# A change to a kernel

A Trainium2 kernel in Tile for eight cores. Each change is traced through the code before it is run; then its result is given, and at the end why.

## The inputs

From the reference program:

~~~python
kernel_name = 'mk_vit_tower_postln_d1_tok_img256_r4_887709'
~~~

The reference program's inputs, by name, type and shape, before any split over the cores:

~~~text
x: bfloat16 [4, 64, 128, 64]
L0_tok_W: bfloat16 [64, 1152]
L0_attn_Wq: bfloat16 [64, 64]
L0_attn_bq: bfloat16 [64]
L0_attn_Wk: bfloat16 [64, 64]
L0_attn_bk: bfloat16 [64]
L0_attn_Wv: bfloat16 [64, 64]
L0_attn_bv: bfloat16 [64]
L0_ffn_Wq_pk: bfloat16 [64, 512]
L0_ffn_pk_keys: bfloat16 [2, 64, 8, 32]
L0_ffn_Wq: bfloat16 [64, 512]
L0_ffn_keys_table: bfloat16 [32768, 64]
L0_ffn_values_table: bfloat16 [32768, 64]
L0_ffn_Wo: bfloat16 [512, 64]
~~~

## The kernel

This version passes the check below.

~~~python
import numpy as np
import ml_dtypes
import concourse.bass as bass
from concourse import mybir
DT = mybir.dt
A = mybir.AluOpType
AF = mybir.ActivationFunctionType
AX = mybir.AxisListType
F32, F16, BF = DT.float32, DT.float16, DT.bfloat16
NEG = -1e30
EPS_SEL = 2.0 ** -10
CUT = 40.0
ALL = ("core_a", "core_b", "hbm")
RG = [list(range(8))]
def input_shard_spec():
    return {
        "x": (("core_a", "core_b"), None, None, None),
        "L0_ffn_pk_keys": (None, None, ALL, None),
        "L0_ffn_Wq": (None, ALL),
        "L0_ffn_keys_table": (ALL, None),
        "L0_ffn_values_table": (ALL, None),
        "L0_ffn_Wo": (ALL, None),
    }
def _consts():
    k = np.arange(9)[:, None]
    p = np.arange(16)[None]
    ang = 2 * np.pi * k * p / 16
    dft = np.concatenate([np.cos(ang), -np.sin(ang)]) / 4.0
    dft[np.abs(dft) < 1e-12] = 0.0
    i = np.arange(128)
    ident = np.eye(128, dtype=np.float32)
    m_qk = np.where(i[None, :] <= i[:, None], 0.0, NEG)
    m_kq = np.where(i[:, None] <= i[None, :], 0.0, NEG)
    sq = np.concatenate([ident, m_qk, m_kq], axis=1).astype(ml_dtypes.bfloat16)
    off = np.stack([np.full(128, NEG), np.zeros(128)]).astype(np.float32)
    return dft.astype(np.float16), sq, off
def kernel(tc, ins, outs):
    nc = tc.nc
    V, S, G, PE = nc.vector, nc.scalar, nc.gpsimd, nc.tensor
    dft_np, sq_np, off_np = _consts()
    dft_d = nc.inline_tensor(dft_np, name="c_dft")
    sq_d = nc.inline_tensor(sq_np, name="c_sq")
    off_d = nc.inline_tensor(off_np, name="c_off")
    pid = nc.partition_id()
    half = pid % 2
    from contextlib import ExitStack
    with ExitStack() as st:
        cp = st.enter_context(tc.tile_pool(name="const", bufs=1))
        wp = st.enter_context(tc.tile_pool(name="work", bufs=2))
        psx = st.enter_context(tc.tile_pool(name="psx", bufs=3, space=bass.MemoryType.PSUM))
        psm = st.enter_context(tc.tile_pool(name="psm", bufs=3, space=bass.MemoryType.PSUM))
        psk = st.enter_context(tc.tile_pool(name="psk", bufs=1, space=bass.MemoryType.PSUM))
        pso = st.enter_context(tc.tile_pool(name="pso", bufs=1, space=bass.MemoryType.PSUM))
        def ptile(name):
            return psm.tile([128, 512], F32, name=name, tag="m")
        xf = cp.tile([128, 72, 64], BF, name="xf")
        wtok = cp.tile([18, 64, 2, 64], BF, name="wtok")
        dft = cp.tile([18, 16], F16, name="dft")
        x = ins["x"]
        nc.sync.dma_start(out=wtok[:, :, 0, :], in_=ins["L0_tok_W"].rearrange("d (q c) -> q d c", c=64))
        nc.scalar.dma_start(out=dft[:], in_=dft_d[:, :])
        nc.sync.dma_start(out=xf[0:64, :, :], in_=x[0, :, 0:72, :])
        nc.sync.dma_start(out=xf[64:128, 0:64, :], in_=x[0, :, 64:128, :])
        sq = cp.tile([128, 384], BF, name="sq")
        nc.scalar.dma_start(out=sq[:], in_=sq_d[:, :])
        ident, m_qk, m_kq = sq[:, 0:128], sq[:, 128:256], sq[:, 256:384]
        wqa = cp.tile([128, 64], BF, name="wqa")
        wka = cp.tile([128, 64], BF, name="wka")
        wva = cp.tile([128, 65], BF, name="wva")
        for t in (wqa, wka, wva):
            V.memset(t[:], 0.0)
        V.memset(wva[64:65, 64:65], 1.0)
        for t, w, b in ((wqa, "Wq", "bq"), (wka, "Wk", "bk"), (wva, "Wv", "bv")):
            nc.scalar.dma_start(out=t[0:64, 0:64], in_=ins["L0_attn_" + w][:, :])
        for t, w, b in ((wqa, "Wq", "bq"), (wka, "Wk", "bk"), (wva, "Wv", "bv")):
            nc.sync.dma_start(out=t[64:65, 0:64], in_=ins["L0_attn_" + b][:].unsqueeze(0))
        kin = cp.tile([128, 64], BF, name="kin")
        V.memset(kin[:], 0.0)
        for p in range(2):
            nc.sync.dma_start(out=kin[64 * p:64 * p + 64, 32 * p:32 * p + 32],
                              in_=ins["L0_ffn_pk_keys"][p, :, 0, :])
        offv = cp.tile([128, 1], F32, name="offv")
        nc.sync.dma_start(out=offv[:], in_=off_d[bass.ds(half, 1), :].rearrange("a p -> p a"))
        wx = cp.tile([64, 128], BF, name="wx")
        for p in range(2):
            nc.sync.dma_start(out=wx[:, p * 32:p * 32 + 32],
                              in_=ins["L0_ffn_Wq_pk"][:, bass.ds(pid * 32 + p * 256, 32)])
        nc.sync.dma_start(out=wx[:, 64:128], in_=ins["L0_ffn_Wq"][:, :])
        wo = cp.tile([128, 64], BF, name="wo")
        V.memset(wo[64:128, :], 0.0)
        nc.sync.dma_start(out=wo[0:64, :], in_=ins["L0_ffn_Wo"][:, :])
        tab = cp.tile([128, 32, 128], BF, name="tab")
        nc.sync.dma_start(out=tab[:, :, 0:64], in_=ins["L0_ffn_values_table"].rearrange("(c p) d -> p c d", p=128))
        nc.sync.dma_start(out=tab[:, :, 64:128], in_=ins["L0_ffn_keys_table"].rearrange("(c p) d -> p c d", p=128))
        wz = cp.tile([128, 512], BF, name="wz")
        V.memset(wz[:], 0.0)
        ones = cp.tile([128, 128], BF, name="ones")
        V.memset(ones[:], 1.0)
        act0 = cp.tile([128, 1], F32, name="act0")
        S.activation(act0[:], wz[:, 0:1], AF.Exp)
        ps_w = ptile("ps_w")
        for i in range(16):
            PE.matmul(ps_w[:], wz[:, 0:128], wz[:], start=True, stop=True)
        h0s = cp.tile([128, 1024], F16, name="h0s")
        V.memset(h0s[64:128, :], 0.0)
        V.memset(h0s[64:65, :], 1.0)
        q1 = cp.tile([128, 512], F16, name="q1")
        V.memset(q1[64:128, :], 0.0)
        k1 = cp.tile([128, 1024], F16, name="k1")
        V.memset(k1[64:128, :], 0.0)
        V.memset(k1[64:65, :], 1.0)
        neghalf = cp.tile([128, 4], F32, name="neghalf")
        G.memset(neghalf[:], -0.5)
        kaug = cp.tile([128, 64, 64], BF, name="kaug")
        kaf = kaug[:].rearrange("q a b -> q (a b)")
        G.memset(kaf[64:128, :], 0.0)
        G.memset(kaf[64:66, :], 1.0)
        qg = [cp.tile([128, 512], F16, name=f"qg{i}") for i in range(3)]
        for t in qg:
            G.memset(t[64:128, :], 0.0)
        vt = [cp.tile([128, 512], BF, name=f"vt{i}") for i in range(2)]
        for t in vt:
            G.memset(t[64:128, :], 0.0)
        qa = cp.tile([128, 4096], F16, name="qa")
        kx = cp.tile([128, 4096], F16, name="kx")
        vwa = cp.tile([128, 32, 65], F16, name="vwa")
        ps_ma = psx.tile([128, 32, 16], F32, name="ps_ma", tag="x")
        ps_mb = psx.tile([128, 32, 16], F32, name="ps_mb", tag="x")
        for g in range(4):
            gs = slice(g * 16, g * 16 + 16)
            V.tensor_copy(wtok[:, gs, 1, :], wtok[:, gs, 0, :])
            for d in range(g * 16, g * 16 + 16):
                PE.matmul((ps_ma if d < 32 else ps_mb)[:, d % 32, :], wtok[:, d, :, :].rearrange("q u c -> q (u c)"), dft[:],
                          start=True, stop=True)
        m16 = cp.tile([128, 16, 64], F16, name="m16")
        S.copy(m16[:, :, 0:32], ps_ma[:].rearrange("q d p -> q p d"))
        V.tensor_copy(m16[:, :, 32:64], ps_mb[:].rearrange("q d p -> q p d"))
        V.tensor_copy(xf[64:128, 64:72, :], xf[64:128, 63:64, :].broadcast_to([64, 8, 64]))
        xv = xf[:].rearrange("q (n p) v -> q n p v", p=8)
        ps_l, ps_u = ptile("ps_l"), ptile("ps_u")
        for p in range(16):
            n0, pp = (0, p) if p < 8 else (1, p - 8)
            for u, ps in ((0, ps_l), (1, ps_u)):
                PE.matmul(ps[0:64, :], m16[64 * u:64 * u + 64, p, :],
                          xv[64 * u:64 * u + 64, n0:n0 + 8, pp, :].rearrange("q n v -> q v n"),
                          start=(p == 0), stop=(p == 15))
        h0v = h0s[0:64, :].rearrange("q (h v n) -> q h v n", h=2, n=16)
        for hf in range(2):
            vs = bass.ds(half * 32, 32) if hf == 0 else bass.ds(32 - half * 32, 32)
            for u, ps in ((0, ps_l), (1, ps_u)):
                src = ps[0:64, :].rearrange("q (v n) -> q v n", n=8)[:, vs, :]
                dst = h0v[:, hf, :, 8 * u:8 * u + 8]
                V.tensor_copy(dst, src)
        ps = ptile("ps_kt")
        PE.matmul(ps[0:64, 0:128], kin[:], ident, start=True, stop=True)
        kbd = cp.tile([128, 128], BF, name="kbd")
        G.memset(kbd[:], 0.0)
        S.copy(kbd[0:64, :], ps[0:64, 0:128])
        G.tensor_copy(kaug[0:32, :, :], kbd[0:32, 0:64].unsqueeze(1).broadcast_to([32, 64, 64]))
        G.tensor_copy(kaug[32:64, :, :], kbd[32:64, 64:128].unsqueeze(2).broadcast_to([32, 64, 64]))
        G.memset(qa[0:64, :], 0.0)
        G.memset(kx[0:64, :], 0.0)
        G.memset(kx[0:1, :], 1.0)
        G.memset(kx[32:33, :], 1.0)
        G.memset(vwa[:, :, 64:65], 1.0)
        ps = ptile("ps_q")
        PE.matmul(ps[0:64, :], wqa[:], h0s[:, 0:512], start=True, stop=True)
        S.mul(q1[0:64, :], ps[0:64, :], 0.125)
        for i in range(2):
            ps = psx.tile([128, 512], F32, name="ps_k", tag="x")
            PE.matmul(ps[0:64, :], wka[:], h0s[:, i * 512:i * 512 + 512], start=True, stop=True)
            (S.copy if i else V.tensor_copy)(k1[0:64, i * 512:i * 512 + 512], ps[0:64, :])
        v1 = cp.tile([128, 8, 65], F16, name="v1")
        h0t = cp.tile([128, 4, 64], F32, name="h0t")
        def to_row(nmx, row):
            ps = ptile("ps_row")
            p0 = 64 if row is None else 0
            for i in range(4):
                PE.matmul(ps[p0:p0 + 1, i * 128:i * 128 + 128], nmx[:, i:i + 1], ident, start=True, stop=True)
            return ps[p0:p0 + 1, :]
        mx = cp.tile([128, 4, 2], F32, name="mx1")
        for i in range(4):
            w = (i + 1) * 128
            ps = ptile("ps_s")
            PE.matmul(ps[:, w - 128:w], ident, m_qk, start=True, stop=True)
            PE.matmul(ps[:, 0:w], q1[:, i * 128:i * 128 + 128], k1[:, 0:w], start=False, stop=True, skip_group_check=True)
            V.tensor_reduce(mx[:, i, 0:1], ps[:, 0:w], axis=AX.X, op=A.max)
            ps = psx.tile([128, 512], F32, name="ps_s", tag="x")
            PE.matmul(ps[:], q1[:, i * 128:i * 128 + 128], k1[:, 512:1024], start=True, stop=True)
            V.tensor_reduce(mx[:, i, 1:2], ps[:], axis=AX.X, op=A.max)
        for g in range(2):
            ps = ptile("ps_v")
            pv = ps[:, 0:260].rearrange("q (a b) -> q a b", b=65)
            for i in range(4):
                t = g * 4 + i
                PE.matmul(pv[:, i, :], h0s[:, t * 128:t * 128 + 128], wva[:], start=True, stop=True)
            S.copy(v1[:, g * 4:g * 4 + 4, :], pv)
        ps = ptile("ps_h0t")
        ph = ps[:, 0:256].rearrange("q (a b) -> q a b", b=64)
        for i in range(4):
            PE.matmul(ph[:, i, :], h0s[0:64, i * 128:i * 128 + 128], ident[0:64, 0:64], start=True, stop=True)
        S.copy(h0t[:], ph)
        mxo = cp.tile([128, 4], F32, name="mxo1")
        V.scalar_tensor_tensor(out=mxo[:], in0=mx[:, :, 1], scalar=offv[:, 0:1], in1=mx[:, :, 0], op0=A.add, op1=A.max)
        nmx = cp.tile([128, 4], BF, name="nmx1")
        V.tensor_scalar(nmx[:], mxo[:], -1.0, None, A.mult)
        row = to_row(nmx, None)
        S.copy(q1[64:65, :], row)
        po = pso.tile([128, 4, 65], F32, name="po1", tag="o")
        pts = []
        def pv1(kb):
            lo, pt = pts[kb]
            for i in range(lo // 128, 4):
                PE.matmul(po[:, i, :], pt[:, i * 128:i * 128 + 128], v1[:, kb, :],
                          start=(kb == 0 and i == 0), stop=True, skip_group_check=True)
        for kb in range(8):
            lo = kb * 128 if kb < 4 else 0
            ps = ptile("ps_st")
            if kb < 4:
                PE.matmul(ps[:, lo:lo + 128], ident, m_kq, start=True, stop=True)
            PE.matmul(ps[:, lo:512], k1[:, kb * 128:kb * 128 + 128], q1[:, lo:512], start=(kb >= 4), stop=True, skip_group_check=True)
            pt = wp.tile([128, 512], F16, name="pt", tag="pt", bufs=4)
            S.activation(pt[:, lo:512], ps[:, lo:512], AF.Exp, bias=(0.0 if kb < 4 else offv[:, 0:1]))
            pts.append((lo, pt))
            if kb:
                pv1(kb - 1)
        pv1(7)
        def layernorm(z, out_of, n):
            st6 = wp.tile([128, 4, 6], F32, name="st6", tag="st6")
            mv = wp.tile([128, 4, 2], F32, name="mv", tag="mv")
            rstd = wp.tile([128, 4], F32, name="rstd", tag="rstd")
            for i in range(n):
                V.bn_stats(st6[:, i, :], z[:, i, :])
            for i in range(n):
                V.bn_aggr(mv[:, i, :], st6[:, i, :])
            V.tensor_scalar(rstd[:, 0:n], mv[:, 0:n, 1], 1e-5, None, A.add)
            G.tensor_tensor(out=rstd[:, 0:n], in0=rstd[:, 0:n], in1=neghalf[:, 0:n], op=A.pow)
            yield
            for i in range(n):
                V.tensor_scalar(out_of(i), z[:, i, :], mv[:, i, 0:1], rstd[:, i:i + 1], A.subtract, A.mult)
        rs = cp.tile([128, 4], F32, name="rs1")
        V.reciprocal(rs[:], po[:, :, 64])
        z1 = cp.tile([128, 4, 64], F32, name="z1")
        for i in range(4):
            V.scalar_tensor_tensor(out=z1[:, i, :], in0=po[:, i, 0:64], scalar=rs[:, i:i + 1], in1=h0t[:, i, :],
                                   op0=A.mult, op1=A.add)
        h16 = cp.tile([128, 4, 64], F16, name="h16")
        for _ in layernorm(z1[:], lambda i: h16[:, i, :], 4):
            pass
        ht = cp.tile([64, 512], F16, name="ht")
        ps = ptile("ps_ht")
        for i in range(4):
            PE.matmul(ps[0:64, i * 128:i * 128 + 128], h16[:, i, :], ident, start=True, stop=True)
        V.tensor_copy(ht[:], ps[0:64, :])
        hall = cp.tile([64, 8, 512], F16, name="hall")
        with tc.collective(replica_groups=RG, shared_outs=[hall[:]], sems=1) as cc:
            (recv,) = cc.sems
            cc.remote_dma_broadcast_einops(hall[:], ht[:], remote_sem=recv, repeat="R p f -> S p R f")
            cc.wait_inc(recv, 16, acquire=[hall[:]])
        wx_s = cp.tile([64, 128], BF, name="wx_s")
        V.tensor_copy(wx_s[:, 0:64], wx[:, 0:64])
        V.tensor_scalar(wx_s[:, 64:128], wx[:, 64:128], 0.125, None, A.mult)
        hres = cp.tile([64, 4, 128], F16, name="hres")
        V.tensor_copy(hres[:], hall[:].rearrange("q (g a) t -> q g (a t)", a=2)[:, :, bass.ds(pid * 128, 128)])
        part = cp.tile([128, 4, 512], F16, name="part")
        zbs, rzs = {}, {}
        crow = nc.dram_tensor("crow", [8, 8, 128], F16)
        zrow = nc.dram_tensor("zrow", [8, 4, 128], F32)
        def front(r, i0=0, n=4):
            qr = qg[r % 3]
            if i0 == 0:
                ps = ptile("ps_qp")
                PE.matmul(ps[:], wx_s[:], hall[:, r, :], start=True, stop=True)
                yield
                S.copy(qr[0:64, :], ps[0:64, :])
                S.copy(qa[64:128, r * 512:r * 512 + 512], ps[64:128, :])
                rzs[r] = wp.tile([128, 4], F32, name="rz", tag="rz", bufs=4)
                yield
            ps = ptile("ps_s2")
            for i in range(n):
                c0 = (i0 + i) * 128
                PE.matmul(ps[:, i * 128:i * 128 + 128], qr[:, c0:c0 + 128], kbd[:], start=True, stop=True)
            yield
            sv = ps[:].rearrange("q (a b) -> q a b", b=128)
            if r > 0:
                ss = wp.tile([128, 4, 128], F32, name="ss", tag="ss")
                S.copy(ss[:], sv)
                sv = ss[:]
                yield
            t16 = wp.tile([128, 4, 2, 16], F32, name="t16", tag="t16")
            for i in range(n):
                src = [sv[:, i, p * 64:p * 64 + 64] for p in range(2)]
                s2 = [wp.tile([128, 64], F32, name="s2", tag="s2", bufs=8) for _ in range(2)]
                for p in range(2):
                    V.max(t16[:, i, p, 0:8], src[p])
                for p in range(2):
                    V.match_replace(s2[p][:], in_to_replace=t16[:, i, p, 0:8], in_values=src[p], imm_value=-3e38)
                for p in range(2):
                    V.max(t16[:, i, p, 8:16], s2[p][:])
                yield
            cand = wp.tile([128, 4, 50], F32, name="cand", tag="cand")
            off = 0
            for r0 in range(8):
                L = 16 // (r0 + 1)
                V.tensor_tensor(out=cand[:, 0:n, off:off + L], in0=t16[:, 0:n, 1, 0:L],
                                in1=t16[:, 0:n, 0, r0:r0 + 1].broadcast_to([128, n, L]), op=A.add)
                off += L
            V.tensor_tensor(out=cand[:, 0:n, off:off + 8], in0=t16[:, 0:n, 0, 8:16],
                            in1=t16[:, 0:n, 1, 0:1].broadcast_to([128, n, 8]), op=A.add)
            yield
            f16_ = wp.tile([128, 4, 16], F32, name="f16_", tag="f16_")
            for i in range(0, n, 2):
                c2 = [wp.tile([128, 50], F32, name="c2", tag="c2", bufs=4) for _ in range(2)]
                for k in range(2):
                    V.max(f16_[:, i + k, 0:8], cand[:, i + k, :])
                for k in range(2):
                    V.match_replace(c2[k][:], in_to_replace=f16_[:, i + k, 0:8], in_values=cand[:, i + k, :], imm_value=-3e38)
                for k in range(2):
                    V.max(f16_[:, i + k, 8:16], c2[k][:])
                yield
            cc_ = wp.tile([128, 4], F32, name="cc_", tag="cc_")
            chl = wp.tile([128, 2, 4], F16, name="chl", tag="chl")
            V.scalar_tensor_tensor(out=cc_[:, 0:n], in0=f16_[:, 0:n, 0], scalar=EPS_SEL - CUT, in1=f16_[:, 0:n, 15],
                                   op0=A.add, op1=A.max)
            V.tensor_scalar(cc_[:, 0:n], cc_[:, 0:n], -1.0, EPS_SEL, A.mult, A.add)
            V.tensor_copy(chl[:, 0, 0:n], cc_[:, 0:n])
            V.tensor_tensor(out=f16_[:, 0:n], in0=f16_[:, 0:n], in1=cc_[:, 0:n].unsqueeze(2).broadcast_to([128, n, 16]), op=A.add)
            V.tensor_tensor(out=chl[:, 1, 0:n], in0=cc_[:, 0:n], in1=chl[:, 0, 0:n], op=A.subtract)
            if r > 1:
                nc.sync.dma_start(out=crow[r].rearrange("a p -> p a"), in_=chl[:].rearrange("p h i -> p (h i)"))
                nc.sync.dma_start(out=qr[64:66, :], in_=crow[r].rearrange("(h i) p -> h (i p)", h=2))
            else:
                ps = ptile("ps_c")
                for i in range(n):
                    PE.matmul(ps[64:66, i * 128:i * 128 + 128], chl[:, :, i], ident, start=True, stop=True)
                yield
                S.copy(qr[64:66, i0 * 128:(i0 + n) * 128], ps[64:66, 0:n * 128])
            yield
            ez = wp.tile([128, 4, 16], BF, name="ez", tag="ez")
            S.activation(ez[:, 0:n], f16_[:, 0:n], AF.Exp)
            yield
            rz = rzs[r]
            V.tensor_reduce(rz[:, i0:i0 + n], ez[:, 0:n], axis=AX.X, op=A.add)
            V.reciprocal(rz[:, i0:i0 + n], rz[:, i0:i0 + n])
            nc.sync.dma_start(out=zrow[r, i0:i0 + n, :].rearrange("a p -> p a"), in_=rz[:, i0:i0 + n])
            if i0 + n == 4:
                zb = wp.tile([128, 512], F32, name="zb", tag="zb", bufs=3)
                nc.sync.dma_start(out=zb[:], in_=zrow[r].rearrange("a p -> (a p)").unsqueeze(0).broadcast_to([128, 512]))
                zbs[r] = zb
            yield
        def values(r):
            ps = ptile("ps_vw")
            pw = ps[:, 0:256].rearrange("q (a b) -> q a b", b=64)
            for i in range(4):
                PE.matmul(pw[:, i, :], vt[r % 2][:, i * 128:i * 128 + 128], wo[:], start=True, stop=True)
            yield
            V.tensor_tensor(out=vwa[:, r * 4:r * 4 + 4, 0:64], in0=pw,
                            in1=rzs.pop(r)[:].unsqueeze(2).broadcast_to([128, 4, 64]), op=A.mult)
            yield
        oas = {}
        def attn(r, kr):
            diag = kr == r
            k0, q0 = kr * 512, r * 512
            mx = wp.tile([128, 4], F32, name="mx", tag="mx")
            pend = []
            for i in range(4):
                q = qa[:, q0 + i * 128:q0 + i * 128 + 128]
                w = (i + 1) * 128 if diag else 512
                ps = ptile("ps_s")
                if diag:
                    PE.matmul(ps[:, w - 128:w], ident, m_qk, start=True, stop=True)
                PE.matmul(ps[:, 0:w], q, kx[:, k0:k0 + w], start=not diag, stop=True, skip_group_check=True)
                if pend:
                    V.tensor_reduce(*pend.pop(), axis=AX.X, op=A.max)
                pend.append((mx[:, i:i + 1], ps[:, 0:w]))
                yield
            V.tensor_reduce(*pend.pop(), axis=AX.X, op=A.max)
            nmx = wp.tile([128, 4], F16, name="nmx", tag="nmx")
            V.tensor_scalar(nmx[:], mx[:], -1.0, None, A.mult)
            yield
            p0 = 32 if diag else 0
            ps = ptile("ps_row")
            for i in range(4):
                PE.matmul(ps[p0:p0 + 1, i * 128:i * 128 + 128], nmx[:, i:i + 1], ident, start=True, stop=True)
            yield
            S.copy(qa[p0:p0 + 1, q0:q0 + 512], ps[p0:p0 + 1, :])
            merge = diag and r in oas
            if merge:
                fab = wp.tile([128, 2, 4], F32, name="fab", tag="fab")
                V.tensor_scalar(fab[:, 0, :], nmx[:], 0.0, None, A.min)
                V.tensor_scalar(fab[:, 1, :], nmx[:], 0.0, -1.0, A.max, A.mult)
            yield "gate"
            if merge:
                S.activation(fab[:], fab[:], AF.Exp)
            po = pso.tile([128, 4, 65], F32, name="po", tag="o")
            def pv():
                kb, lo, pt = pend.pop(0)
                for i in range(lo // 128, 4):
                    PE.matmul(po[:, i, :], pt[:, i * 128:i * 128 + 128], vwa[:, kr * 4 + kb, :],
                              start=(kb == 0 and i == 0), stop=True, skip_group_check=True)
            for kb in range(4):
                lo = kb * 128 if diag else 0
                ps = ptile("ps_st")
                if diag:
                    PE.matmul(ps[:, lo:lo + 128], ident, m_kq, start=True, stop=True)
                PE.matmul(ps[:, lo:512], kx[:, k0 + kb * 128:k0 + kb * 128 + 128], qa[:, q0 + lo:q0 + 512],
                          start=not diag, stop=True, skip_group_check=True)
                if pend:
                    pv()
                pt = wp.tile([128, 512], F16, name="pt", tag="pt", bufs=4)
                S.activation(pt[:, lo:512], ps[:, lo:512], AF.Exp)
                pend.append((kb, lo, pt))
                yield "st"
            pv()
            if merge:
                oa = oas.pop(r)
                V.tensor_tensor(out=oa[:], in0=oa[:], in1=fab[:, 0, :].unsqueeze(2).broadcast_to([128, 4, 65]), op=A.mult)
            yield "st"
            if not diag:
                oa = cp.tile([128, 4, 65], F32, name=f"oa{r}")
                V.tensor_copy(oa[:], po[:])
                oas[r] = oa
                yield
                return
            src = po
            if merge:
                src = wp.tile([128, 4, 65], F32, name="om", tag="om")
                V.tensor_tensor(out=src[:], in0=po[:], in1=fab[:, 1, :].unsqueeze(2).broadcast_to([128, 4, 65]), op=A.mult)
                V.tensor_tensor(out=src[:], in0=src[:], in1=oa[:], op=A.add)
            rs = wp.tile([128, 4], F32, name="rs", tag="rs")
            V.reciprocal(rs[:], src[:, :, 64])
            V.tensor_tensor(out=part[:, r // 2, (r % 2) * 256:(r % 2) * 256 + 256].rearrange("q (a b) -> q a b", b=64),
                            in0=src[:, :, 0:64], in1=rs[:].unsqueeze(2).broadcast_to([128, 4, 64]), op=A.mult)
            if r % 2:
                exchs.append(exchange(r // 2))
            yield
        def exchange(g):
            prc = wp.tile([128, 8, 64], F16, name="prc", tag="prc")
            with tc.collective(replica_groups=RG, shared_outs=[prc[:]], sems=1) as cc:
                (recv,) = cc.sems
                cc.remote_dma_broadcast_einops(prc[:], part[:, g, :].rearrange("p (s f) -> p s f", f=64),
                                               remote_sem=recv, rearrange="R p S f -> S p R f")
                cc.wait_inc(recv, 16, acquire=[prc[:]])
            for _ in range(5):
                yield
            ps = ptile("ps_y")
            PE.matmul(ps[:, 0:64], hres[:, g, :], ident[0:64, 0:64], start=True, stop=False)
            for h in range(8):
                PE.matmul(ps[:, 0:64], ident, prc[:, h, :], start=False, stop=(h == 7))
            yield
            y = wp.tile([128, 64], BF, name="y", tag="y")
            for _ in layernorm(ps[:, 0:64].unsqueeze(1), lambda i: y[:], 1):
                yield
                yield
                yield
            yall = wp.tile([128, 8, 64], BF, name="yall", tag="yall")
            with tc.collective(replica_groups=RG, shared_outs=[yall[:]], sems=1) as cc:
                (recv,) = cc.sems
                cc.remote_dma_broadcast_einops(yall[:], y[:], remote_sem=recv, repeat="R p f -> S p R f")
                cc.wait_inc(recv, 16, acquire=[yall[:]])
            nc.sync.dma_start(out=outs[0][g, :, :].rearrange("(t p) d -> p t d", p=128), in_=yall[:])
            yield
        units = [(0, h * 256, 256, list(range(4 * k, 4 * k + 4))) for h in range(2) for k in range(8)]
        units += [(r, 0, 512, [2 * k, 2 * k + 1]) for r in range(1, 8) for k in range(16)]
        NU = len(units)
        for _ in front(0, 0, 2):
            pass
        fronts, attns, exchs, ret = [], [], [], []
        kvs, left = {}, {r: 16 for r in range(8)}
        es, bs = {}, {}
        def is_pool(t):
            return t % 2 == 0 or t % 32 == 7
        def advance(queue):
            while queue:
                try:
                    return next(queue[0])
                except StopIteration:
                    queue.pop(0)
        ready = {}
        def advance_attn():
            advance(attns)
            for g in attns[1:2]:
                if ready.get(g) != "gate":
                    ready[g] = next(g, "gate")
        def xpart(t, h):
            r, lo, n, chunks = units[t]
            xs = psx.tile([128, 512], F32, name="xs", tag="x")
            cs = chunks[h * len(chunks) // 2:(h + 1) * len(chunks) // 2]
            for k, j in enumerate(cs):
                PE.matmul(xs[:, k * n:k * n + n], kaf[:, j * 128:j * 128 + 128], qg[r % 3][:, lo:lo + n],
                          start=True, stop=True)
            return xs
        def retrieve(t, w):
            r, lo, n, chunks = units[t]
            if r not in kvs:
                kvs[r] = psk.tile([128, 512], F32, name="kv", tag="kv")
            for k, j in enumerate(chunks):
                first, last = left[r] == 16 and k == 0, k == len(chunks) - 1 and left[r] == 1
                PE.matmul(kvs[r][:, lo:lo + n], tab[:, j, :], w[:, k * n:k * n + n], start=first, stop=last,
                          skip_group_check=True)
            left[r] -= 1
            if left[r] == 0:
                kv = kvs.pop(r)
                zb = zbs.pop(r)
                S.copy(vt[r % 2][0:64, :], kv[0:64, :])
                V.tensor_tensor(out=kx[64:128, r * 512:r * 512 + 512], in0=kv[64:128, :], in1=zb[64:128, :], op=A.mult)
                attns.append(values(r))
                if r < 7 and r % 2 == 0:
                    attns.append(attn(r + 1, r))
                attns.append(attn(r, r))
        ET = mybir.EngineType
        with tc.manual_schedule(engines={ET.SP}):
            xn = [xpart(0, 0), xpart(0, 1)]
            for t in range(NU + 8):
                xc = xn
                if t < NU:
                    e = wp.tile([128, 1024], BF, name="e", tag="e", bufs=8)
                    es[t] = e
                if t + 1 < NU:
                    xn = [xpart(t + 1, 0)]
                if t < NU:
                    for h in range(2):
                        S.activation(e[:, h * 512:h * 512 + 512], xc[h][:], AF.Exp)
                if t + 1 < NU:
                    xn.append(xpart(t + 1, 1))
                for item in [i for i in ret if i[0] <= t]:
                    ret.remove(item)
                    retrieve(*item[1:])
                if t - 1 in es:
                    b = wp.tile([128, 1024], BF, name="b", tag="b", bufs=8)
                    V.tensor_scalar(b[:], es[t - 1][:], 1.0, None, A.is_ge)
                    bs[t - 1] = b
                for d in (1, 2):
                    if t - d in bs and is_pool(t - d) == (d == 1):
                        w = wp.tile([128, 1024], BF, name="w", tag="w", bufs=8)
                        (G if d == 1 else V).tensor_tensor(out=w[:], in0=bs.pop(t - d)[:], in1=es.pop(t - d)[:], op=A.mult)
                        u0 = (t - d) // 16 * 16
                        ret.append((max(t + (4 if d == 1 else 1), u0 + 5), t - d, w))
                if t == 0:
                    fronts.append(front(0, 2, 2))
                    fronts.append(front(1))
                elif t % 16 == 10 and t // 16 + 2 < 8:
                    fronts.append(front(t // 16 + 2))
                advance(fronts)
                if t < 8:
                    advance(fronts)
                advance_attn()
                advance(exchs)
            while attns or exchs:
                advance(attns)
                advance(exchs)
~~~

## The check

Each version is built for the chip and then run in the instruction-level simulator with its race detector on. The run must end, and the outputs must be finite and agree with the reference within bounds. A version can fail by a data race, a semaphore race, a deadlock, NaN or inf, wrong values, a read of memory that it has not written, or a refusal by the build. The simulator fills memory that was never written with NaN and refuses most reads of bytes that still belong to an earlier tile. Tile gives a tile its slot at its first write; tiles of one tag take their slots in the order in which the code first writes them, while other ready work may be reordered; a deadlock over slots is found when the kernel is built.

## Change 1, to the kernel above

~~~diff
--- before.py
+++ after.py
@@ -172,59 +172,6 @@
             (S.copy if i else V.tensor_copy)(k1[0:64, i * 512:i * 512 + 512], ps[0:64, :])
         v1 = cp.tile([128, 8, 65], F16, name="v1")
         h0t = cp.tile([128, 4, 64], F32, name="h0t")
-        def to_row(nmx, row):
-            ps = ptile("ps_row")
-            p0 = 64 if row is None else 0
-            for i in range(4):
-                PE.matmul(ps[p0:p0 + 1, i * 128:i * 128 + 128], nmx[:, i:i + 1], ident, start=True, stop=True)
-            return ps[p0:p0 + 1, :]
-        mx = cp.tile([128, 4, 2], F32, name="mx1")
-        for i in range(4):
-            w = (i + 1) * 128
-            ps = ptile("ps_s")
-            PE.matmul(ps[:, w - 128:w], ident, m_qk, start=True, stop=True)
-            PE.matmul(ps[:, 0:w], q1[:, i * 128:i * 128 + 128], k1[:, 0:w], start=False, stop=True, skip_group_check=True)
-            V.tensor_reduce(mx[:, i, 0:1], ps[:, 0:w], axis=AX.X, op=A.max)
-            ps = psx.tile([128, 512], F32, name="ps_s", tag="x")
-            PE.matmul(ps[:], q1[:, i * 128:i * 128 + 128], k1[:, 512:1024], start=True, stop=True)
-            V.tensor_reduce(mx[:, i, 1:2], ps[:], axis=AX.X, op=A.max)
-        for g in range(2):
-            ps = ptile("ps_v")
-            pv = ps[:, 0:260].rearrange("q (a b) -> q a b", b=65)
-            for i in range(4):
-                t = g * 4 + i
-                PE.matmul(pv[:, i, :], h0s[:, t * 128:t * 128 + 128], wva[:], start=True, stop=True)
-            S.copy(v1[:, g * 4:g * 4 + 4, :], pv)
-        ps = ptile("ps_h0t")
-        ph = ps[:, 0:256].rearrange("q (a b) -> q a b", b=64)
-        for i in range(4):
-            PE.matmul(ph[:, i, :], h0s[0:64, i * 128:i * 128 + 128], ident[0:64, 0:64], start=True, stop=True)
-        S.copy(h0t[:], ph)
-        mxo = cp.tile([128, 4], F32, name="mxo1")
-        V.scalar_tensor_tensor(out=mxo[:], in0=mx[:, :, 1], scalar=offv[:, 0:1], in1=mx[:, :, 0], op0=A.add, op1=A.max)
-        nmx = cp.tile([128, 4], BF, name="nmx1")
-        V.tensor_scalar(nmx[:], mxo[:], -1.0, None, A.mult)
-        row = to_row(nmx, None)
-        S.copy(q1[64:65, :], row)
-        po = pso.tile([128, 4, 65], F32, name="po1", tag="o")
-        pts = []
-        def pv1(kb):
-            lo, pt = pts[kb]
-            for i in range(lo // 128, 4):
-                PE.matmul(po[:, i, :], pt[:, i * 128:i * 128 + 128], v1[:, kb, :],
-                          start=(kb == 0 and i == 0), stop=True, skip_group_check=True)
-        for kb in range(8):
-            lo = kb * 128 if kb < 4 else 0
-            ps = ptile("ps_st")
-            if kb < 4:
-                PE.matmul(ps[:, lo:lo + 128], ident, m_kq, start=True, stop=True)
-            PE.matmul(ps[:, lo:512], k1[:, kb * 128:kb * 128 + 128], q1[:, lo:512], start=(kb >= 4), stop=True, skip_group_check=True)
-            pt = wp.tile([128, 512], F16, name="pt", tag="pt", bufs=4)
-            S.activation(pt[:, lo:512], ps[:, lo:512], AF.Exp, bias=(0.0 if kb < 4 else offv[:, 0:1]))
-            pts.append((lo, pt))
-            if kb:
-                pv1(kb - 1)
-        pv1(7)
         def layernorm(z, out_of, n):
             st6 = wp.tile([128, 4, 6], F32, name="st6", tag="st6")
             mv = wp.tile([128, 4, 2], F32, name="mv", tag="mv")
@@ -238,30 +185,87 @@
             yield
             for i in range(n):
                 V.tensor_scalar(out_of(i), z[:, i, :], mv[:, i, 0:1], rstd[:, i:i + 1], A.subtract, A.mult)
-        rs = cp.tile([128, 4], F32, name="rs1")
-        V.reciprocal(rs[:], po[:, :, 64])
-        z1 = cp.tile([128, 4, 64], F32, name="z1")
-        for i in range(4):
-            V.scalar_tensor_tensor(out=z1[:, i, :], in0=po[:, i, 0:64], scalar=rs[:, i:i + 1], in1=h0t[:, i, :],
-                                   op0=A.mult, op1=A.add)
-        h16 = cp.tile([128, 4, 64], F16, name="h16")
-        for _ in layernorm(z1[:], lambda i: h16[:, i, :], 4):
-            pass
-        ht = cp.tile([64, 512], F16, name="ht")
-        ps = ptile("ps_ht")
-        for i in range(4):
-            PE.matmul(ps[0:64, i * 128:i * 128 + 128], h16[:, i, :], ident, start=True, stop=True)
-        V.tensor_copy(ht[:], ps[0:64, :])
-        hall = cp.tile([64, 8, 512], F16, name="hall")
-        with tc.collective(replica_groups=RG, shared_outs=[hall[:]], sems=1) as cc:
-            (recv,) = cc.sems
-            cc.remote_dma_broadcast_einops(hall[:], ht[:], remote_sem=recv, repeat="R p f -> S p R f")
-            cc.wait_inc(recv, 16, acquire=[hall[:]])
+        hall = cp.tile([64, 2, 8, 256], F16, name="hall")
+        def attn1(hq):
+            c0, tiles = 256 * hq, (2 * hq, 2 * hq + 1)
+            mx = cp.tile([128, 2, 2], F32, name=f"mx1{hq}")
+            for k, i in enumerate(tiles):
+                w = (i + 1) * 128
+                ps = ptile("ps_s")
+                PE.matmul(ps[:, w - 128:w], ident, m_qk, start=True, stop=True)
+                PE.matmul(ps[:, 0:w], q1[:, i * 128:i * 128 + 128], k1[:, 0:w], start=False, stop=True, skip_group_check=True)
+                V.tensor_reduce(mx[:, k, 0:1], ps[:, 0:w], axis=AX.X, op=A.max)
+                ps = psx.tile([128, 512], F32, name="ps_s", tag="x")
+                PE.matmul(ps[:], q1[:, i * 128:i * 128 + 128], k1[:, 512:1024], start=True, stop=True)
+                V.tensor_reduce(mx[:, k, 1:2], ps[:], axis=AX.X, op=A.max)
+            mxo = cp.tile([128, 2], F32, name=f"mxo1{hq}")
+            V.scalar_tensor_tensor(out=mxo[:], in0=mx[:, :, 1], scalar=offv[:, 0:1], in1=mx[:, :, 0], op0=A.add, op1=A.max)
+            nmx = cp.tile([128, 2], BF, name=f"nmx1{hq}")
+            V.tensor_scalar(nmx[:], mxo[:], -1.0, None, A.mult)
+            ps = ptile("ps_row")
+            for k in range(2):
+                PE.matmul(ps[64:65, k * 128:k * 128 + 128], nmx[:, k:k + 1], ident, start=True, stop=True)
+            S.copy(q1[64:65, c0:c0 + 256], ps[64:65, 0:256])
+            if hq == 0:
+                values1()
+            po = pso.tile([128, 2, 65], F32, name="po1", tag="o")
+            groups = [(4, 5), (6, 7), (0, 1), (2, 3)][:3 + hq]
+            first = True
+            for grp in groups:
+                ps = ptile("ps_st")
+                pt = wp.tile([128, 512], F16, name="pt", tag="pt", bufs=4)
+                off, parts = 0, []
+                for kb in grp:
+                    lo = max(kb * 128 - c0, 0) if kb < 4 else 0
+                    diag = kb in tiles
+                    n = 256 - lo
+                    if diag:
+                        PE.matmul(ps[:, off:off + 128], ident, m_kq, start=True, stop=True)
+                    PE.matmul(ps[:, off:off + n], k1[:, kb * 128:kb * 128 + 128], q1[:, c0 + lo:c0 + 256],
+                              start=not diag, stop=True, skip_group_check=True)
+                    parts.append((kb, lo, off))
+                    off += n
+                S.activation(pt[:, 0:off], ps[:, 0:off], AF.Exp, bias=(offv[:, 0:1] if grp[0] >= 4 else 0.0))
+                for kb, lo, o in parts:
+                    for k in range(lo // 128, 2):
+                        PE.matmul(po[:, k, :], pt[:, o + k * 128 - lo:o + k * 128 - lo + 128], v1[:, kb, :],
+                                  start=first, stop=True, skip_group_check=True)
+                        first = False
+            rs = cp.tile([128, 2], F32, name=f"rs1{hq}")
+            V.reciprocal(rs[:], po[:, :, 64])
+            z1 = cp.tile([128, 2, 64], F32, name=f"z1{hq}")
+            for k in range(2):
+                V.scalar_tensor_tensor(out=z1[:, k, :], in0=po[:, k, 0:64], scalar=rs[:, k:k + 1], in1=h0t[:, tiles[k], :],
+                                       op0=A.mult, op1=A.add)
+            h16 = cp.tile([128, 2, 64], F16, name=f"h16{hq}")
+            for _ in layernorm(z1[:], lambda k: h16[:, k, :], 2):
+                pass
+            ht = cp.tile([64, 256], F16, name=f"ht{hq}")
+            ps = ptile("ps_ht")
+            for k in range(2):
+                PE.matmul(ps[0:64, k * 128:k * 128 + 128], h16[:, k, :], ident, start=True, stop=True)
+            V.tensor_copy(ht[:], ps[0:64, 0:256])
+            with tc.collective(replica_groups=RG, shared_outs=[hall[:, hq]], sems=1) as cc:
+                (recv,) = cc.sems
+                cc.remote_dma_broadcast_einops(hall[:, hq], ht[:], remote_sem=recv, repeat="R p f -> S p R f")
+                cc.wait_inc(recv, 16, acquire=[hall[:, hq]])
+        def values1():
+            for g in range(2):
+                ps = ptile("ps_v")
+                pv = ps[:, 0:260].rearrange("q (a b) -> q a b", b=65)
+                for i in range(4):
+                    t = g * 4 + i
+                    PE.matmul(pv[:, i, :], h0s[:, t * 128:t * 128 + 128], wva[:], start=True, stop=True)
+                S.copy(v1[:, g * 4:g * 4 + 4, :], pv)
+            ps = ptile("ps_h0t")
+            ph = ps[:, 0:256].rearrange("q (a b) -> q a b", b=64)
+            for i in range(4):
+                PE.matmul(ph[:, i, :], h0s[0:64, i * 128:i * 128 + 128], ident[0:64, 0:64], start=True, stop=True)
+            S.copy(h0t[:], ph)
+        attn1(0)
         wx_s = cp.tile([64, 128], BF, name="wx_s")
         V.tensor_copy(wx_s[:, 0:64], wx[:, 0:64])
         V.tensor_scalar(wx_s[:, 64:128], wx[:, 64:128], 0.125, None, A.mult)
-        hres = cp.tile([64, 4, 128], F16, name="hres")
-        V.tensor_copy(hres[:], hall[:].rearrange("q (g a) t -> q g (a t)", a=2)[:, :, bass.ds(pid * 128, 128)])
         part = cp.tile([128, 4, 512], F16, name="part")
         zbs, rzs = {}, {}
         crow = nc.dram_tensor("crow", [8, 8, 128], F16)
@@ -269,13 +273,15 @@
         def front(r, i0=0, n=4):
             qr = qg[r % 3]
             if i0 == 0:
-                ps = ptile("ps_qp")
-                PE.matmul(ps[:], wx_s[:], hall[:, r, :], start=True, stop=True)
-                yield
-                S.copy(qr[0:64, :], ps[0:64, :])
-                S.copy(qa[64:128, r * 512:r * 512 + 512], ps[64:128, :])
                 rzs[r] = wp.tile([128, 4], F32, name="rz", tag="rz", bufs=4)
-                yield
+            ca, cb = i0 * 128, (i0 + n) * 128
+            ps = ptile("ps_qp")
+            for c in range(ca, cb, 256):
+                PE.matmul(ps[:, c:c + 256], wx_s[:], hall[:, c // 256, r, :], start=True, stop=True)
+            yield
+            S.copy(qr[0:64, ca:cb], ps[0:64, ca:cb])
+            S.copy(qa[64:128, r * 512 + ca:r * 512 + cb], ps[64:128, ca:cb])
+            yield
             ps = ptile("ps_s2")
             for i in range(n):
                 c0 = (i0 + i) * 128
@@ -465,6 +471,11 @@
         NU = len(units)
         for _ in front(0, 0, 2):
             pass
+        attn1(1)
+        hres = cp.tile([64, 4, 128], F16, name="hres")
+        tile_off = (pid // 4) * 256 + (pid % 4) // 2 * 2048 + (pid % 2) * 128
+        for g in range(4):
+            V.tensor_copy(hres[:, g, :], hall[:].rearrange("q b r c -> q (b r c)")[:, bass.ds(tile_off + g * 512, 128)])
         fronts, attns, exchs, ret = [], [], [], []
         kvs, left = {}, {r: 16 for r in range(8)}
         es, bs = {}, {}
~~~

### Trace

Step 1. Hunks in order.
- Hunk 1 removes the single pass of attention 1: `to_row`, `mx1`, the v1/h0t production, `po1`, `pv1`.
- Hunk 2 removes the z1/h16/ht tail and the single collective. `hall` becomes `[64, 2, 8, 256]`. `attn1(hq)` handles 256 query columns with its own collective into `hall[:, hq]`; it touches tags "m", "x", "o", "pt" and q1 row 64. `values1()` is called inside half 0. `attn1(0)` runs, and the old `hres` copy goes.
- Hunk 3, `front`: the projection and its two copies now run for every call on columns ca:cb, with two yields that formerly existed only for `i0 == 0`.
- Hunk 4: `attn1(1)` comes after `front(0, 0, 2)`; `hres` is built by four copies with a computed offset.

Step 2. Score groups in `attn1`. For hq=0, `groups` is (4,5), (6,7), (0,1).
- kb=4: lo=0, n=256, off 0; kb=5: off 256. Total is 512, one bank.
- kb=0 is diagonal: the mask matmul writes 0:128 with start, then `start=not diag` is False over 0:256. The Trainium skill's PSUM page says first_mm clears the bits of the whole bank, so 0:128 adds and 128:256 overwrites.
- kb=1: lo=128, n=128, off=256. Its mask clears bits again, but bits only; the finished kb=0 columns keep their data.
- For hq=1, kb=0,1 give lo=0 with no mask; kb=2 gives lo=0, kb=3 gives lo=128, off=256.

`pt[:, 0:off]` is written in full (512 or 384) before it is read.

Step 3. PV indices. For kb=1, hq=0: k runs over range(1,2), and the slice is 256+128-128 = 256 to 384, which is right. `first` is True once, on k=0. The k=1 columns then have clear bits and overwrite, and later matmuls add. Groups share no column. `po1` has one slot in tag "o"; half 0's readers precede half 1's first write in the code, so no cycle over that slot appears.

Step 4. Does row 64 of q1 disturb the second half's max? Half 0 writes only `q1[64:65, 0:256]`; columns 256:512 still hold 0 from the memset when half 1 reads them. `values1` is bound before `attn1(0)` is called, and v1 and h0t are written before the PV matmuls. `layernorm` with n=2 reads only what it wrote.

Step 5. Collectives. Each half has its own `recv`, its own `ht`, and a disjoint part of `hall`. A remote write to half 1 that arrives early cannot hit half 0, which `front(0,0,2)` reads as `hall[:, 0, 0, :]`. Each wait counts 16 on its own semaphore. Nothing was read from half 1 before it is acquired.

Step 6. `hres` offset. The old index was r = 2g + pid//4, t = (pid%4)*128. The new flat index is b*2048 + r*256 + c, with b=(pid%4)//2 and c=(pid%2)*128. For pid=7, g=3: 256+2048+128+1536 = 3968, ending at 4096, which is the extent. For pid=2, g=0: 2048, that is b=1, r=0, t=256, equal to the old 256. It agrees.

Step 7. `front` data. `front(0,2,2)` has ca=256, cb=512, and c=256 reads `hall[:, 1, 0, :]`. It writes `qr[0:64, 256:512]` and `qa[64:128, 256:512]`. A full front issues two start matmuls in one bank on disjoint columns without accumulation, so nothing is lost. `rzs` is set at i0 == 0.

Step 8. The two added yields move work in the main loop. Is every `qg` row still written before its reader is issued? Segments of `front(0,2,2)`:
- 1 projection, 2 copies, 3 s2, 4 and 5 the top-16 loop, 6 cand, 7 the f16_ loop, 8 ps_c, 9 the copy into `qr[64:66]`, 10 ez, 11 the end.

Before the change it had 9. Calls to `advance(fronts)` number two per trip for t<8, so the copy in call 9 falls at t=4. Its first reader is `xpart(8, ·)`, issued at t=7 (unit 8 has lo=256). This one is in time.

Step 9. `front(1)` is queued behind. The call that exhausts the first generator pops it and runs the next one's first segment, so segment k of `front(1)` is call 11+k.
- Segments: 1 projection, 2 copies, 3 s2, 4 ss, 5 to 8 the loop, 9 cand, 10 and 11 the f16_ loop, 12 ps_c (r=1 takes the else branch), 13 `S.copy(qr[64:66, ...], ...)`.

So the copy is call 24. After t=7 there have been 16 calls; t=8 gives 17, and t=15 gives 24. The copy is therefore issued at the end of trip t=15.

Step 10. First reader of `qg[1]`. Units 0 to 15 are r=0; unit 16 is (1, 0, 512, [0, 1]). In trip t=15 the lines `xn = [xpart(t + 1, 0)]` and `xn.append(xpart(t + 1, 1))` stand before `advance(fronts)`. Both matmuls read `qg[r % 3][:, lo:lo + n]` over 128 partitions, with rows 64:66 still holding the zeros of `G.memset(t[64:128, :], 0.0)`. The dependency follows code order, so the later copy is merely a write after this read. Before the change the copy was call 9+13 = 22, at t=13, two trips ahead.

Step 11. Consequence. Rows 64:66 carry the minus-threshold shift; `kaf[64:66, :]` is 1. For unit 16, experts 0 to 255 and all 512 tokens of r=1 get unshifted scores. `V.tensor_scalar(b[:], es[t - 1][:], 1.0, None, A.is_ge)` then keeps every expert with score ≥ 0, roughly half if the scores are centred, instead of those among the top sixteen. Their weights exp(s) also mismatch `zb` and `rz`, which come from shifted scores. The sums feed kx and vwa of r=1 and hence `part` for that sequence. The memory was written, so there is no uninitialised read, and the values stay finite for moderate scores.

Step 12. Remaining fronts. `front(1)` ends at call 26 (t=17). `front(2)` starts at t=18 and its crow DMA is segment 12, t=29, before `xpart(32)` at t=31. `front(3)` starts at t=32 and its DMA is at t=43, before t=47. Only unit 16 is hit.

Step 13. Weighing. The halved attention, the collectives, the offset and the PSUM use hold on the printed lines. The fault of step 10 occurs on every schedule, since it is fixed by code order: the threshold row of sequence 1 comes one trip too late. No race or hang is expected from it. The forecast is a finite mismatch in sequence 1; the remaining doubt is whether the residual and the final normalisation shrink it below the bounds, as the input scales are not printed.

Verdict before the run: it gives wrong values (chance of passing: 8 in 100).

### Result

The version produced NaN or inf.

~~~text
concourse.bass_interp.WorkerFailure: Worker process crashed during simulation: 1 (exit code 1), 2 (exit code 1), 3 (exit code 1), 4 (exit code 1), 5 (exit code 1), 6 (exit code 1), 7 (exit code 1), 8 (exit code 1)
Worker 1 raised bass_rust.NonfiniteError: kx_204 has 7549 nonfinite elements, 46.075439453125%
(The other workers' errors are in this exception's `raised`, and on stderr.)
~~~

## Trying a fix

Steps 9 to 11 found it. `kx_204`'s 7549 nonfinite elements, 46.075 percent of a 128 by 128 block, fit rows 64:128 of one `kx` key block: unshifted weights from unit 16 overflow, likely in `kx`'s F16. Two additional early `advance(fronts)` calls must offset `front`'s new yields.

~~~diff
--- before.py
+++ after.py
@@ -554,5 +554,5 @@
                     fronts.append(front(t // 16 + 2))
                 advance(fronts)
-                if t < 8:
+                if t < 10:
                     advance(fronts)
                 advance_attn()
~~~

By the end of t=9 there are 20 calls, so call 24, the copy into rows 64:66 of `qg[1]`, falls at t=13, before `xpart(16, 0)` at t=15. `front(1)` then ends at t=15 and later fronts keep their former trips. No tile is added. The remaining risk is a second fault in the halved attention, the `hall` collectives or the `hres` offset that the early crash hid; recounting those found none. Chance of passing: 88 in 100.

The patched version passed the check.

The pass confirms that the two extra advances in trips 8 and 9 cure the fault; the patched version was not run on a chip. "Two additional early `advance(fronts)` calls must offset" overstates the need: with one, call 24 falls in trip 14, still ahead of the read in trip 15. The halved attention stays whole. The run does not show which read of `kx` failed.

## Why change 1 failed

The rule comes from code order: a read takes the value of the last write that stands before it in the code, and a later write only waits for that read. Before the change the copy came two trips before its first reader, protected by the number of segments alone; no line ties the two together. A chip would be harmed: it would run the same reads of zeros.

The trace in hindsight. Steps 8 to 10 found the cause, and their counts hold on recount. Step 11 went wrong: "the values stay finite for moderate scores" was assumed, with no dtype followed into the write to `kx` in `retrieve`. Step 13 then left only the input scale as doubt, and only about whether the error would be too small.

The code showed the narrow place: `kx = cp.tile([128, 4096], F16, name="kx")` receives `kv[64:128, :]` times `zb[64:128, :]`. A threshold near 11 already brings a product of order one close to 65504, the most that F16 holds, since exp(11) is about 59900. `CUT = 40.0` also shows that the design allows for scores tens apart. The input scale is not printed, so the exact count could not be foretold, but NaN or inf deserved more weight than finite wrong values. The trace named no second fault, and the patched version showed none.

To carry over. When yields are added to a generator that a loop advances a fixed number of times, recount the trip of each write against its first reader. When a normalising shift is lost, follow the values to the narrowest dtype before calling them finite.
